# A change to a kernel

A Trainium2 kernel in raw Bass. Each change is traced through the code before it is run; then its result is given, and at the end why.

## The inputs

From the reference program:

~~~python
kernel_name = 'mk_prb_d1_jaxref_r8_58ccf2'
_drawn_inputs = setup_inputs
def setup_inputs(seed: int=0):
    np.random.seed(seed)
    _w = jnp.asarray
    def _L0_attn_setup():
        import jax, jax.numpy as jnp
        import numpy as np
        B, S, D = (2, 256, 256)
        N_HEADS, N_KV_HEADS = (16, 4)
        HEAD_DIM = D // N_HEADS
        def _apply_rope(xh, positions):
            Dh = xh.shape[-1]
            half = Dh // 2
            freqs = 1.0 / 10000.0 ** (jnp.arange(half, dtype=jnp.float32) / half)
            angles = positions[:, None].astype(jnp.float32) * freqs[None, :]
            cos, sin = (jnp.cos(angles), jnp.sin(angles))
            xp = xh.reshape(*xh.shape[:-1], half, 2)
            x0, x1 = (xp[..., 0], xp[..., 1])
            r0 = x0 * cos - x1 * sin
            r1 = x0 * sin + x1 * cos
            return jnp.stack([r0, r1], axis=-1).reshape(xh.shape)
        key = jax.random.key(seed)
        ks = jax.random.split(key, 5)
        x = jax.random.normal(ks[0], (B, S, D), dtype=jnp.float32)
        W_q = jax.random.normal(ks[1], (D, D), dtype=jnp.float32) * 0.02
        W_k = jax.random.normal(ks[2], (D, N_KV_HEADS * HEAD_DIM), dtype=jnp.float32) * 0.02
        W_v = jax.random.normal(ks[3], (D, N_KV_HEADS * HEAD_DIM), dtype=jnp.float32) * 0.02
        W_o = jax.random.normal(ks[4], (D, D), dtype=jnp.float32) * 0.02
        return {'x': x, 'W_q': W_q, 'W_k': W_k, 'W_v': W_v, 'W_o': W_o}
    _L0_attn_in = _L0_attn_setup()
    def _L0_ffn_setup():
        import jax, jax.numpy as jnp
        import numpy as np
        NUM_EXPERTS = 8
        TOP_K = 2
        HIDDEN = 256
        INTER = 256
        SWIGLU_LIMIT = 7.0
        BATCH, SEQ = (4, 256)
        key = jax.random.key(seed)
        k0, k1, k2, k3, k4 = jax.random.split(key, 5)
        x = jax.random.normal(k0, (BATCH, SEQ, HIDDEN), jnp.float32)
        Wr = jax.random.normal(k1, (HIDDEN, NUM_EXPERTS), jnp.float32) * 0.02
        Wg = jax.random.normal(k2, (NUM_EXPERTS, HIDDEN, INTER), jnp.float32) * 0.02
        Wu = jax.random.normal(k3, (NUM_EXPERTS, HIDDEN, INTER), jnp.float32) * 0.02
        Wd = jax.random.normal(k4, (NUM_EXPERTS, INTER, HIDDEN), jnp.float32) * 0.02
        return {'hidden_states': x, 'Wr': Wr, 'Wg': Wg, 'Wu': Wu, 'Wd': Wd}
    _L0_ffn_in = _L0_ffn_setup()
    _d = {'L0_attn_x': _L0_attn_in['x'], 'L0_attn_W_q': _L0_attn_in['W_q'], 'L0_attn_W_k': _L0_attn_in['W_k'], 'L0_attn_W_v': _L0_attn_in['W_v'], 'L0_attn_W_o': _L0_attn_in['W_o'], 'L0_ffn_Wr': _L0_ffn_in['Wr'], 'L0_ffn_Wg': _L0_ffn_in['Wg'], 'L0_ffn_Wu': _L0_ffn_in['Wu'], 'L0_ffn_Wd': _L0_ffn_in['Wd']}
    _x0 = _d['L0_attn_x']
    _d['L0_attn_x'] = jax.random.normal(jax.random.fold_in(jax.random.key(seed), 1), (2, 1024, 256), dtype=_x0.dtype)
    del _x0
    return _d
def setup_inputs(seed=0):
    import zlib
    import numpy as np
    out = dict(_drawn_inputs(seed))
    spreads = {}
    factors = {'L0_attn_W_q': 8.0,
     'L0_attn_W_k': 8.0,
     'L0_attn_W_v': 8.0,
     'L0_attn_W_o': 8.0,
     'L0_ffn_Wr': 5.458,
     'L0_ffn_Wg': 4.736,
     'L0_ffn_Wu': 4.683,
     'L0_ffn_Wd': 4.686}
    for name, (base, spread) in spreads.items():
        noise = np.random.default_rng([zlib.crc32(name.encode()), seed]).standard_normal(out[name].shape)
        drawn = base * np.exp(spread * noise) if base else spread * noise
        out[name] = jnp.asarray(drawn.astype(out[name].dtype))
    for name, factor in factors.items():
        out[name] = (out[name] * factor).astype(out[name].dtype)
    return out
~~~

## The kernel

This version passes the check below. Parts that the changes do not touch are left out, as marked.

~~~python
import math
from contextlib import ExitStack
import numpy as np
import concourse.bass as bass
from concourse import mybir
F32 = mybir.dt.float32
F32R = mybir.dt.float32r
I32 = mybir.dt.int32
U32 = mybir.dt.uint32
ALU = mybir.AluOpType
ACT = mybir.ActivationFunctionType
X_AXIS = mybir.AxisListType.X
P = 128
HD = 16
LN_EPS = 1e-5
CLAMP = 7.0
FAR = 3.0e38
def build(nc, x, w_q, w_k, w_v, w_o, w_r, w_g, w_u, w_d, cos_t, sin_t, out):
    B, S, D = x.shape
    C = D // P
    NH = w_q.shape[1] // HD
    KV = w_k.shape[1] // HD
    R = NH // KV
    E, _, F = w_g.shape
    NT = B * S // P
    ST_T = S // P
    G = B * KV
    HALF = S // 2
    KT = S // P
    QT = HALF // P
    TB = 4
    STACK = 4 * HD
    AUG = STACK + 2
    SLOTS = 2 * NT + E
    NA = R * QT * 2
    TURN = 4
    NI = NA + 1
# ... lines 38 to 41 left out
    q_hl = nc.dram_tensor("q_hl", [B, NH, 2 * HD, S], F32, kind="Internal").ap()
    k_st = nc.dram_tensor("k_st", [B, KV, STACK, S], F32, kind="Internal").ap()
    rows_in = nc.dram_tensor("rows_in", [SLOTS * P, D], F32, kind="Internal").ap()
    rows_out = nc.dram_tensor("rows_out", [SLOTS * P, D], F32, kind="Internal").ap()
    with ExitStack() as ctx:
        def sb(name, shape, dt=F32):
            return ctx.enter_context(nc.sbuf_tensor(name, shape, dt))
        def sem(name):
            return ctx.enter_context(nc.semaphore(name))
        big = sb("big", [P, E * C * 3 * F])
        wgu = big[:, 0:E * C * 2 * F].rearrange("p (e c n) -> p e c n", e=E, c=C)
        wdn = big[:, E * C * 2 * F:].rearrange("p (e c n) -> p e c n", e=E, c=C)
        attn_t = big[:, 0:KV * B * S].rearrange("p (k t) -> p k t", k=KV)
        probs = [big[:, KV * B * S + i * R * HALF:KV * B * S + (i + 1) * R * HALF]
                 .rearrange("p (r q) -> p r q", r=R) for i in range(2)]
        xs = sb("xs", [P, NT, D])
        xn = sb("xn", [P, NT, D])
        xn_t = [sb(f"xn_t{k}", [P, C, HALF]) for k in range(2 * B)]
        wqk = sb("wqk", [P, C, (NH + KV) * HD])
        wvr = sb("wvr", [P, C, KV * HD + E])
        wo_s = sb("wo_s", [P, KV, D])
        cos_s = sb("cos_s", [P, S])
        sin_s = sb("sin_s", [P, S])
        rope_a = [sb(f"rope_a{m}", [P, HALF]) for m in range(3)]
        rope_b = [sb(f"rope_b{m}", [P, HALF]) for m in range(3)]
        rope_hi = [sb(f"rope_hi{m}", [P, HALF], F32R) for m in range(3)]
        rope_lo = [sb(f"rope_lo{m}", [P, HALF], F32R) for m in range(3)]
        stats = [sb(f"stats{h}", [P, TB, 6]) for h in range(2)]
        mean_var = [sb(f"mean_var{h}", [P, TB, 2]) for h in range(2)]
# ... lines 71 to 99 left out
        spare = xn[:, :, :].rearrange("p t d -> p (t d)")
        def in_spare(n, width):
            return spare[:, n * width:(n + 1) * width]
        rows = [in_spare(i, D) for i in range(4)]
        rows_t = [in_spare(4 + i, D).rearrange("p (c n) -> p c n", c=C) for i in range(2)]
        act_g = [in_spare(6 + i, F) for i in range(2)]
        act_h = [in_spare(8 + i, F) for i in range(2)]
        act_t = [in_spare(10 + i, F).rearrange("p (c n) -> p c n", c=C) for i in range(2)]
        y_s = [in_spare(12 + i, D) for i in range(4)]
        o_q = in_spare(2, HALF)
        o_n = in_spare(3, HALF)
        o_t = [in_spare(h, HALF) for h in range(2)]
        qa = [sb(f"qa{h}", [P, R, HALF], F32R) for h in range(2)]
        qb = [sb(f"qb{h}", [P, R, HALF], F32R) for h in range(2)]
        ka = [sb(f"ka{p}", [P, S], F32R) for p in range(2)]
        kb = [sb(f"kb{p}", [P, S], F32R) for p in range(2)]
        v_st = [sb(f"v_st{p}", [P, KT, 32]) for p in range(2)]
        mx = [sb(f"mx{h}", [P, R * QT, 2]) for h in range(2)]
        neg_mx = sb("neg_mx", [P, R * QT])
        m_hi = [sb(f"m_hi{h}", [R * QT, P], F32R) for h in range(2)]
        m_lo = [sb(f"m_lo{h}", [R * QT, P], F32R) for h in range(2)]
        rden = sb("rden", [P, HALF // 32])
        y_got = [rope_a[0][:, k * D:(k + 1) * D] for k in range(2)]
        fin = [rope_a[1 + i // 2][:, i % 2 * D:(i % 2 + 1) * D] for i in range(4)]
        bank = [ctx.enter_context(nc.psum_tensor(f"bank{i}", [P, 1024], F32)) for i in range(4)]
        def half_bank(i):
            return bank[i // 2][:, 512 * (i % 2):512 * (i % 2) + 512]
# ... lines 127 to 136 left out
        mx_ps = [half_bank(4), half_bank(5), half_bank(6)]
        o_ps = half_bank(7)
        wo_ps = mx_ps
        x_loaded = [sem(f"x_loaded{k}") for k in range(4)]
        small_loaded = sem("small_loaded")
        wo_loaded = sem("wo_loaded")
        experts_loaded = sem("experts_loaded")
        rows_zeroed = sem("rows_zeroed")
        pool_made = sem("pool_made")
        vec_made = sem("vec_made")
        stacks_padded = sem("stacks_padded")
# ... lines 148 to 197 left out
        divided = sem("divided")
        attn_ready = sem("attn_ready")
        o_t_free = sem("o_t_free")
# ... lines 201 to 203 left out
        wo_ready = sem("wo_ready")
        fin_ready = sem("fin_ready")
        stored = [sem(f"stored{i}") for i in range(4)]
        SHARED = 16
        def shared_with(t):
            n = t - (SLOTS - SHARED)
            return list(range(2 * NA * n // SHARED, 2 * NA * (n + 1) // SHARED))
        def out_tiles(n):
            return (range(0, KT), range(KT, KT + QT), range(KT + QT, NT))[n]
        def uses_before(v):
            return NI * v - 1
        block = ctx.enter_context(nc.Block())
        @block.sync
        def _(sp):
            for k in range(2 * B):
                sp.dma_start(xs[:, k * TB:(k + 1) * TB, :], xt[:, k * TB:(k + 1) * TB, :]).then_inc(x_loaded[k], 16)
            for r in range(R):
                sp.wait_ge(pool_made, 8)
                sp.dma_start(wo_s[32 * r:32 * r + HD, :, :],
                             w_o.rearrange("(r k d) n -> r d k n", r=R, d=HD)[r]).then_inc(wo_loaded, 16)
            sp.dma_start(rows_in.rearrange("(t p) d -> p t d", p=P),
                         zeros[:, :].unsqueeze(1).to_broadcast([P, SLOTS, D])).then_inc(rows_zeroed, 16)
            with sp.Fori(0, E) as e:
                for c in range(C):
                    sp.dma_start(wgu[:, e, c, 0:F], w_g[e, c * P:(c + 1) * P, :]).then_inc(experts_loaded, 16)
# ... lines 229 to 243 left out
            def load_q(dst, done, g, h):
                b, kv = g // KV, g % KV
                src = q_hl[b].rearrange("(r k) d q -> k d r q", k=KV)[kv][:, :, h * HALF:(h + 1) * HALF]
                for j in range(2):
                    sp.dma_start(dst[h][2 * HD * j:2 * HD * (j + 1), :, :].bitcast(F32), src).then_inc(done[h], 16)
            def load_k(dst, done, g, p):
                sp.dma_start(dst[p][0:STACK, :].bitcast(F32), k_st[g // KV, g % KV]).then_inc(done[p], 16)
            def load_m(h):
                for row, part in ((STACK, m_hi), (STACK + 1, m_lo)):
                    sp.dma_start(qb[h][row:row + 1, :, :].rearrange("o r (t c) -> o (r t) c", c=P).bitcast(F32),
                                 part[h][:, :].bitcast(F32)).then_inc(qb_loaded[h], 16)
            def load_rows(t, i):
                sp.dma_start(rows[i][:, :], rows_in[bass.ts(t, P), :]).then_inc(rows_loaded[i], 16)
# ... lines 257 to 278 left out
            def period(g, p, last):
                if not last:
                    load_k(ka, ka_loaded, g + 2, p)
                sp.wait_ge(st_ready, 2 * KT * 2 * g + 1)
                load_k(kb, kb_loaded, g + 1, 1 - p)
                for h in range(2):
                    u = 2 * g + h
                    sp.wait_ge(mx_taken, uses_before(u + 2) + TURN + 1)
                    load_m(1 - h)
                    sp.wait_ge(st_ready, 2 * KT * (u + 1))
                    load_q(qb, qb_loaded, g + 1, h)
                    if not last:
# ... lines 291 to 304 left out
        def _(pool):
            pool.memset(zeros[:, :], 0.0).then_inc(pool_made, 1)
            pool.memset(ident[:, :], 0.0).then_inc(pool_made, 1)
            pool.memset(earlier[:, :], 1.0).then_inc(pool_made, 1)
            pool.memset(ones[:, :], 1.0).then_inc(pool_made, 1)
            pool.memset(wo_s[:, :, :], 0.0).then_inc(pool_made, 1)
            pool.wait_ge(pool_made, 5)
            pool.affine_select(out=ident[:, :], in_=ident[:, :], compare_op=ALU.not_equal, fill=1.0,
                               base=0, pattern=[[-1, P]], channel_multiplier=1).then_inc(pool_made, 1)
            pool.affine_select(out=earlier[:, :], in_=earlier[:, :], compare_op=ALU.is_gt, fill=0.0,
                               base=0, pattern=[[1, P]], channel_multiplier=-1).then_inc(pool_made, 1)
            pool.memset(eps[:, :], LN_EPS).then_inc(pool_made, 1)
            pool.iota(expert_no[:, :, :], pattern=[[0, 2 * NT], [1, E]], base=0, channel_multiplier=0,
                      allow_small_or_imprecise_dtypes=True).then_inc(pool_made, 1)
            pool.iota(limit[:, :, :], pattern=[[0, E], [P, NT]], base=0, channel_multiplier=0,
                      allow_small_or_imprecise_dtypes=True).then_inc(pool_made, 1)
            pool.iota(slot_no[:, :, :], pattern=[[1, SLOTS], [0, E]], base=0, channel_multiplier=0,
                      allow_small_or_imprecise_dtypes=True).then_inc(pool_made, 1)
            for p in range(2):
                pool.memset(v_st[p][:, :, HD + 1:], 0.0).then_inc(pool_made, 1)
                pool.memset(v_st[p][:, :, HD:HD + 1], 1.0).then_inc(pool_made, 1)
            pool.wait_ge(pool_made, 15)
            for n, q in enumerate(qa + qb):
                pool.memset(q[STACK:P, :, :].bitcast(F32), 0.0).then_inc(stacks_padded, 1)
                pool.wait_ge(stacks_padded, n + 1)
            pool.sem_inc(o_t_free, 2)
            pool.wait_ge(places_ready, 1)
            pool.wait_ge(rows_zeroed, 16)
# ... lines 333 to 336 left out
            def store_rows(t, i):
                pool.wait_ge(y_copied, t + 1)
                pool.dma_start(rows_out[bass.ts(t, P), :], y_s[i]).then_inc(y_stored[i], 16)
# ... lines 340 to 342 left out
            def stage_v(g, p):
                pool.tensor_copy(v_st[p][:, :, 0:HD],
                                 v_all[:, (g // KV) * ST_T:(g // KV + 1) * ST_T, (g % KV) * HD:(g % KV + 1) * HD]).then_inc(v_staged, 1)
# ... lines 346 to 351 left out
            def mix_tile(t):
                for k in range(2):
                    pool.indirect_dma_start(
                        out=y_got[k][:, :], out_offset=None, in_=rows_out[:, :],
                        in_offset=bass.IndirectOffsetOnAxis(ap=place_i[:, k * NT + t:k * NT + t + 1], axis=0)
                    ).then_inc(y_gathered, 16)
                pool.wait_ge(y_gathered, 32 * (t + 1))
                for k in range(2):
                    pool.tensor_scalar(y_got[k][:, :], y_got[k][:, :], gate[:, k, t:t + 1], None,
                                       ALU.mult).then_inc(mix, 1)
                pool.wait_ge(mix, 4 * t + 2)
                pool.tensor_tensor(y_got[0][:, :], y_got[0][:, :], y_got[1][:, :], ALU.add).then_inc(mix, 1)
                pool.wait_ge(mix, 4 * t + 3)
                pool.tensor_tensor(xs[:, t, :], xs[:, t, :], y_got[0][:, :], ALU.add).then_inc(mix, 1)
                pool.wait_ge(mix, 4 * t + 4)
            MIX_UNITS = 12
            for u in range(2 * G - 1):
                pool.wait_ge(rden_ready, u + 1)
                pool.tensor_tensor(o_n.rearrange("p (n d) -> p n d", d=32), o_q.rearrange("p (n d) -> p n d", d=32),
                                   rden[:, :].unsqueeze(2).to_broadcast([P, HALF // 32, 32]), ALU.mult).then_inc(divided, 1)
                if u < MIX_UNITS:
                    for t in range(u * NT // MIX_UNITS, (u + 1) * NT // MIX_UNITS):
                        mix_tile(t)
                if u < 2 * G - 2:
                    pool.wait_ge(attn_ready, u + 1)
                    g, q0 = u // 2, (u // 2 // KV) * S + (u % 2) * HALF
                    pool.tensor_copy(attn_t[:, g % KV, q0:q0 + HALF], o_t[u % 2]).then_inc(o_t_free, 1)
                if u % 2 and g < G - 2:
                    pool.wait_ge(products_done, 2 * KT * (g + 1))
                    stage_v(g + 2, g % 2)
        @block.scalar
        def _(act):
            def by_chunk(w):
                return w.rearrange("(c p) n -> p c n", p=P)
            act.dma_start(wvr[:, :, 0:KV * HD], by_chunk(w_v)).then_inc(small_loaded, 16)
            act.dma_start(wvr[:, :, KV * HD:], by_chunk(w_r)).then_inc(small_loaded, 16)
# ... lines 388 to 391 left out
            def copy_columns(k):
                for c in range(C):
                    act.wait_ge(tr_ready, C * k + c + 1)
                    act.activation(xn_t[k][:, c, :], tr_ps[c], ACT.Copy).then_inc(xn_t_ready, 1)
            act.wait_ge(pool_made, 8)
            for k in range(2 * B):
                act.wait_ge(stats_ready, k + 1)
                act.activation(std[k % 2][:, :], mean_var[k % 2][:, :, 1], ACT.Sqrt, bias=eps[:, 0:1]).then_inc(std_ready, 1)
# ... lines 400 to 404 left out
            for k in range(2 * B):
                for m in range(3):
# ... lines 407 to 409 left out
                    act.activation(rope_hi[m][0:rows_m, :], rope_a[m][0:rows_m, :], ACT.Copy).then_inc(hi_ready, 1)
            def expert(t, i, first=False, last=False):
                act.wait_ge(gu_ready, t + 1)
                act.activation(act_g[i], gu_ps[i][:, 0:F], ACT.Silu).then_inc(silu_ready, 1)
                if not first:
                    act.wait_ge(ht_ready, t)
                    act.activation(act_t[1 - i].rearrange("p c n -> p (c n)"), ht_ps[1 - i],
                                   ACT.Copy).then_inc(act_t_ready, 1)
                if not last:
                    act.wait_ge(xt_ready, t + 2)
                    act.activation(rows_t[1 - i].rearrange("p c n -> p (c n)"), xt_ps[1 - i],
                                   ACT.Copy).then_inc(rows_t_ready, 1)
# ... lines 422 to 432 left out
            act.activation(act_t[1].rearrange("p c n -> p (c n)"), ht_ps[1],
                           ACT.Copy).then_inc(act_t_ready, 1)
            def exps(u, first=False):
                for kt in range(KT):
                    s = KT * u + kt
                    if not first or kt >= 2:
                        act.wait_ge(products_done, s - 1)
                    for j in range(2):
                        act.wait_ge(st_ready, 2 * s + j + 1)
                        act.activation(probs[kt % 2][:, 2 * j:2 * j + 2, :].rearrange("p r q -> p (r q)"),
                                       st_ps[j][:, :], ACT.Exp, scale=1.0 / math.sqrt(HD)).then_inc(exp_done, 1)
# ... lines 444 to 447 left out
        def _(dve):
            dve.sem_inc(o_free, 1)
            for b in range(B):
                for h in range(2):
                    k = 2 * b + h
                    t0 = b * ST_T + h * TB
                    N_LN = 2
# ... lines 455 to 479 left out
            def link(ins):
                ins.then_inc(route, 1)
                n_route[0] += 1
                dve.wait_ge(route, n_route[0])
            dve.wait_ge(pool_made, 11)
            dve.wait_ge(vr_taken, 4 * B)
            numbers = expert_no[:, 0:NT, :]
            def pick(lg, k):
                link(nc.vector.tensor_reduce(top[:, k, :], lg[:, :, :], X_AXIS, ALU.max))
                link(nc.vector.tensor_tensor(cand[:, :, :], lg[:, :, :],
                                             top[:, k, :].unsqueeze(2).to_broadcast([P, NT, E]), ALU.is_ge))
                link(nc.vector.scalar_tensor_tensor(cand[:, :, :], cand[:, :, :], -float(E), numbers,
                                                    ALU.mult, ALU.add))
                link(nc.vector.tensor_reduce(choice[:, k, :], cand[:, :, :], X_AXIS, ALU.min))
                link(nc.vector.tensor_scalar(choice[:, k, :], choice[:, k, :], float(E), None, ALU.add))
                link(nc.vector.tensor_tensor(onehot[:, k, :, :], numbers,
                                             choice[:, k, :].unsqueeze(2).to_broadcast([P, NT, E]), ALU.is_equal))
# ... lines 497 to 547 left out
            link(nc.vector.reciprocal(gate[:, 0, :], gate_t[:, 2, :]))
            nc.vector.tensor_tensor(gate[:, 1, :], gate_t[:, 1, :], gate[:, 0, :], ALU.mult).then_inc(gates_ready, 1)
            dve.wait_ge(small_loaded, 16 * 6)
            for k in range(2 * B):
                h = k % 2
                for m in range(3):
# ... lines 554 to 560 left out
                    nc.vector.tensor_tensor(rope_a[m][0:rows_m, :], pj_ps[m][0:rows_m, :],
                                            cos_s[0:rows_m, h * HALF:(h + 1) * HALF], ALU.mult).then_inc(cos_done, 1)
                for m in range(3):
                    rows_m = (P, P, KV * HD)[m]
                    dve.wait_ge(swapped, 3 * k + m + 1)
                    nc.vector.tensor_tensor(rope_b[m][0:rows_m, :], rope_b[m][0:rows_m, :],
                                            sin_s[0:rows_m, h * HALF:(h + 1) * HALF], ALU.mult).then_inc(sin_done, 1)
                for m in range(3):
                    rows_m = (P, P, KV * HD)[m]
# ... lines 570 to 580 left out
            def unit_max(h, a, n):
                i = a + (a >= TURN)
                dve.wait_ge(mx_scored, n + i + 1)
                nc.vector.reduce_max(mx[h][:, a // 2, a % 2:a % 2 + 1], mx_ps[i % 3], axis=X_AXIS).then_inc(mx_taken, 1)
            def join_maxima(h, uses):
                dve.wait_ge(mx_taken, uses)
                nc.vector.tensor_reduce(neg_mx[:, :], mx[h][:, :, :], X_AXIS, ALU.max, negate=True).then_inc(neg_mx_ready, 1)
            def split_maxima(v, h, n, i, sent):
                dve.wait_ge(mx_scored, n + i + 1)
                if sent is not None:
                    dve.wait_ge(qb_loaded[h], sent)
                turned = mx_ps[TURN % 3][0:R * QT, 0:P]
                nc.vector.tensor_copy(m_hi[h][:, :], turned).then_inc(m_hi_ready, 1)
                dve.wait_ge(m_hi_ready, v + 1)
                nc.vector.tensor_tensor(m_lo[h][:, :], turned, m_hi[h][:, :].bitcast(F32), ALU.subtract).then_inc(mx_taken, 1)
            def first_max(n):
                v, a = n // NA, n % NA
                if v:
                    if a == TURN:
                        split_maxima(0, 0, uses_before(1), TURN, None)
                    unit_max(1, a, uses_before(1))
                else:
                    dve.wait_ge(mx_scored, a + 1)
                    nc.vector.reduce_max(mx[0][:, a // 2, a % 2:a % 2 + 1], mx_ps[(a + (a >= TURN)) % 3],
                                         axis=X_AXIS).then_inc(mx_taken, 1)
                if a == NA - 1:
                    join_maxima(v, uses_before(1 + v))
            def expert(t, i):
                dve.wait_ge(silu_ready, t + 1)
                nc.vector.tensor_scalar(act_g[i], act_g[i], CLAMP, -CLAMP, ALU.min, ALU.max).then_inc(clip_done, 1)
                dve.wait_ge(clip_done, t + 1)
                nc.vector.tensor_tensor(act_h[i], gu_ps[i][:, F:2 * F], act_g[i], ALU.mult).then_inc(act_ready, 1)
            def take_y(t, q, i, stores):
                dve.wait_ge(y_ready, t + 1)
                if stores is not None:
                    dve.wait_ge(y_stored[q], stores)
                nc.vector.tensor_copy(y_s[q], y_ps[i]).then_inc(y_copied, 1)
# ... lines 618 to 636 left out
                    first_max(n)
            for t in range(SLOTS - 2, SLOTS):
                take_y(t, t % 4, t % 2, 16 * (SLOTS // 4 - 1))
            def turn_output(u):
                dve.wait_ge(products_done, KT * (u + 1))
                nc.vector.transpose(o_q, o_ps).then_inc(o_free, 1)
                dve.wait_ge(o_free, u + 2)
                nc.vector.reciprocal(rden[:, :], o_q.rearrange("p (n d) -> p n d", d=32)[:, :, HD]).then_inc(rden_ready, 1)
            def turn_back(u, h):
                dve.wait_ge(divided, u + 1)
                dve.wait_ge(o_t_free, u + 1)
                nc.vector.transpose(o_t[h], o_n).then_inc(attn_ready, 1)
            def group(g, first=False):
                for h in range(2):
                    u = 2 * g + h
                    n = uses_before(u + 2)
                    for a in range(NA):
                        if a == TURN:
                            split_maxima(u + 1, 1 - h, n, TURN, None if first and h == 0 else 64 * (g + h))
                        if a == NA - 8 and not (first and h == 0):
                            turn_back(u - 1, 1 - h)
                        unit_max(h, a, n)
                    join_maxima(h, n + NI)
                    turn_output(u)
            group(0, first=True)
            with dve.Fori(1, G - 1) as g:
                group(g)
            u = 2 * G - 2
            split_maxima(u + 1, 1, uses_before(u + 2), 0, 64 * (G - 1))
            turn_back(u - 1, 1)
            def finish(n):
                for t in out_tiles(n):
                    dve.wait_ge(wo_ready, t + 1)
                    if t >= 4:
                        dve.wait_ge(stored[t % 4], 16 * (t // 4))
                    nc.vector.tensor_tensor(fin[t % 4], wo_ps[t % 3][:, 0:D], xs[:, t, :], ALU.add).then_inc(fin_ready, 1)
            dve.wait_ge(mix, 4 * NT)
            finish(0)
            turn_output(u)
            dve.wait_ge(divided, u + 1)
            nc.vector.transpose(attn_t[:, KV - 1, (B - 1) * S:(B - 1) * S + HALF], o_n).then_inc(attn_ready, 1)
            finish(1)
            turn_output(u + 1)
            dve.wait_ge(rden_ready, u + 2)
            nc.vector.tensor_tensor(o_n.rearrange("p (n d) -> p n d", d=32), o_q.rearrange("p (n d) -> p n d", d=32),
                                    rden[:, :].unsqueeze(2).to_broadcast([P, HALF // 32, 32]), ALU.mult).then_inc(divided, 1)
            dve.wait_ge(divided, u + 2)
            nc.vector.transpose(attn_t[:, KV - 1, (B - 1) * S + HALF:B * S], o_n).then_inc(attn_ready, 1)
            finish(2)
        @block.tensor
        def _(pe):
            mm = nc.tensor.matmul
            pe.wait_ge(pool_made, 7)
            def columns(k):
                pe.wait_ge(xn_ready, k + 1)
                for c in range(C):
                    if k:
                        pe.wait_ge(xn_t_ready, C * (k - 1) + c + 1)
                    for j in range(TB):
                        last = nc.tensor.transpose(tr_ps[c][:, j * P:(j + 1) * P],
                                                   xn[:, k * TB + j, c * P:(c + 1) * P], ident[:, :])
                    last.then_inc(tr_ready, 1)
            NV = KV * HD + E
# ... lines 700 to 711 left out
            def queries_keys(k):
                for m in range(3):
                    rows_m = (P, P, KV * HD)[m]
                    if k:
                        pe.wait_ge(swapped, 3 * (k - 1) + m + 1)
                        pe.wait_ge(cos_done, 3 * (k - 1) + m + 1)
                    for c in range(C):
                        last = mm(pj_ps[m][0:rows_m, :], wqk[:, c, m * P:m * P + rows_m], xn_t[k][:, c, :],
                                  start=(c == 0), stop=(c == C - 1))
                    last.then_inc(pj_ready, 1)
# ... lines 722 to 724 left out
            mm(rank_ps[:, 0:2 * NT * E], earlier[:, :], hot, start=True, stop=True)
            mm(total_ps[:, 0:2 * NT * E], ones[:, :], hot, start=True, stop=True).then_inc(counts_ready, 1)
            for k in range(1, 2 * B):
                queries_keys(k)
            def score_max(h, p, a, i, taken):
                r, qt, kh = a // (2 * QT), a // 2 % QT, a % 2
                if taken is not None:
                    pe.wait_ge(mx_taken, taken)
                mm(mx_ps[i % 3], qa[h][:, r, qt * P:(qt + 1) * P], ka[p][:, kh * HALF:(kh + 1) * HALF],
                   start=True, stop=True).then_inc(mx_scored, 1)
            def turn_maxima(v, taken):
                pe.wait_ge(neg_mx_ready, v + 1)
                pe.wait_ge(mx_taken, taken)
                nc.tensor.transpose(mx_ps[TURN % 3][0:R * QT, 0:P], neg_mx[:, :], ident[:, :]).then_inc(mx_scored, 1)
            def first_max(n):
                v, a = n // NA, n % NA
                i = a + (a >= TURN)
                if a == 0:
                    pe.wait_ge(qa_loaded[v], 32)
                if v:
                    if a == TURN:
                        turn_maxima(0, uses_before(1) + TURN - 2)
                    score_max(1, 0, a, i, uses_before(1) + i - 2)
                else:
                    score_max(0, 0, a, i, a - 1 if a >= 2 else None)
            expert_reg = [pe.alloc_register(f"expert{i}") for i in range(4)]
            def load_expert(t, i):
                pe.reg_load(expert_reg[i], slot_ei[0:1, bass.ds(t, 1)])
            def expert_of(i):
                return pe.snap(expert_reg[i], min_val=0, max_val=E - 1)
            def to_columns(t, i):
                for c in range(C):
                    last = nc.tensor.transpose(xt_ps[i % 2][:, c * P:(c + 1) * P], rows[i][:, c * P:(c + 1) * P], ident[:, :])
                last.then_inc(xt_ready, 1)
            def gate_up(t, i):
                e = expert_of(i)
                pe.wait_ge(rows_t_ready, t + 1)
                for c in range(C):
                    last = mm(gu_ps[i % 2][:, :], rows_t[i % 2][:, c, :], wgu[:, e, c, :], start=(c == 0), stop=(c == C - 1))
                last.then_inc(gu_ready, 1)
            def act_columns(t, i, reused=True):
                pe.wait_ge(act_ready, t + 1)
                if reused:
                    pe.wait_ge(act_t_ready, t)
                for c in range(C):
                    last = nc.tensor.transpose(ht_ps[i % 2][:, c * P:(c + 1) * P], act_h[i % 2][:, c * P:(c + 1) * P], ident[:, :])
                last.then_inc(ht_ready, 1)
            def down(t, i, reused):
                e = expert_of(i)
                if reused:
                    pe.wait_ge(y_copied, t)
                pe.wait_ge(act_t_ready, t + 1)
                for c in range(C):
                    last = mm(y_ps[i % 2], act_t[i % 2][:, c, :], wdn[:, e, c, :], start=(c == 0), stop=(c == C - 1))
                last.then_inc(y_ready, 1)
            def expert(t, i, loads, first=False, last=False, beside=()):
                def products(n):
                    for x in n:
                        first_max(x)
# ... lines 784 to 813 left out
            for t in range(SLOTS - 2, SLOTS):
                down(t, t % 4, True)
            def scores(h, p, kt, s, j):
                if s is not None:
                    pe.wait_ge(exp_done, 2 * (s - 1) + j + 1)
                for r in (2 * j, 2 * j + 1):
                    last = mm(st_ps[j][:, (r - 2 * j) * HALF:(r - 2 * j + 1) * HALF],
                              kb[p][:, kt * P:(kt + 1) * P], qb[h][:, r, :], start=True, stop=True)
                last.then_inc(st_ready, 1)
            def values(p, kt, s, u):
                pe.wait_ge(exp_done, 2 * (s + 1))
                if kt == 0:
                    pe.wait_ge(o_free, u + 1)
                for r in range(R):
                    last = mm(o_ps[32 * r:32 * (r + 1), :], v_st[p][:, kt, :], probs[kt % 2][:, r, :],
                              start=(kt == 0), stop=(kt == KT - 1))
                last.then_inc(products_done, 1)
            pe.wait_ge(y_copied, SLOTS)
            pe.wait_ge(kb_loaded[0], 16)
            pe.wait_ge(qb_loaded[0], 64)
            for j in range(2):
                scores(0, 0, 0, None, j)
            def project_tile(t, kvs):
                for kv in kvs:
                    if kv == 0:
                        if t >= 3:
                            pe.wait_ge(fin_ready, t - 2)
                        if t == 0:
                            pe.wait_ge(wo_loaded, 16 * R)
                            pe.wait_ge(o_t_free, 2 + 2 * KV)
                            pe.wait_ge(mx_taken, uses_before(2 * G) + 1)
                        if t == KT:
                            pe.wait_ge(o_t_free, 2 * G)
                    if kv == KV - 1 and t == KT:
                        pe.wait_ge(attn_ready, 2 * G - 1)
                    if kv == KV - 1 and t == KT + QT:
                        pe.wait_ge(attn_ready, 2 * G)
                    last = mm(wo_ps[t % 3][:, 0:D], attn_t[:, kv, t * P:(t + 1) * P], wo_s[:, kv, :],
                              start=(kv == 0), stop=(kv == KV - 1))
                if kvs[-1] == KV - 1:
                    last.then_inc(wo_ready, 1)
            def project(n, kt):
                tiles = out_tiles(n)
                jobs = [(t, kv) for t in tiles for kv in range(KV)]
                for t, kv in jobs[len(jobs) * kt // KT:len(jobs) * (kt + 1) // KT]:
                    project_tile(t, [kv])
            def group(g, p, last):
                for h in range(2):
                    u = 2 * g + h
                    n = uses_before(u + 2)
                    def maximum(a):
                        if not last:
                            if a == TURN:
                                turn_maxima(u + 1, n + TURN - 2)
                            i = a + (a >= TURN)
                            score_max(h, 1 - p, a, i, n + i - 2)
                    for kt in range(KT):
                        s = KT * u + kt
                        if not last and kt == 0:
                            pe.wait_ge(qa_loaded[h], 32 * (g + 2))
                            if h == 0:
                                pe.wait_ge(ka_loaded[1 - p], 16 * ((g - p) // 2 + p) + 16)
                        if last and h == 0 and kt == 0:
                            turn_maxima(u + 1, n)
                        if kt == KT - 1 and h == 0:
                            pe.wait_ge(qb_loaded[1], 64 * (g + 1))
                        if kt == KT - 1 and h == 1 and not last:
                            pe.wait_ge(kb_loaded[1 - p], 16 * ((g - p) // 2 + p) + 16)
                            pe.wait_ge(qb_loaded[0], 64 * (g + 2))
                        for j in range(2):
                            maximum(4 * kt + j)
                            if kt < KT - 1:
                                scores(h, p, kt + 1, s + 1, j)
                            elif h == 0:
                                scores(1, p, 0, s + 1, j)
                            elif not last:
                                scores(0, 1 - p, 0, s + 1, j)
                        maximum(4 * kt + 2)
                        if last:
                            project(h, kt)
                        if h == 0 and kt == 0:
                            pe.wait_ge(v_staged, g + 1)
                        values(p, kt, s, u)
                        maximum(4 * kt + 3)
            with pe.Fori(0, G // 2 - 1) as j:
                for p in range(2):
                    group(2 * j + p, p, False)
            group(G - 2, 0, False)
            group(G - 1, 1, True)
            for t in out_tiles(2):
                project_tile(t, range(KV))
def rope_tables(seq):
    half = HD // 2
    freqs = (np.float32(1.0) / np.power(np.float32(10000.0), np.arange(half, dtype=np.float32) / np.float32(half))).astype(np.float32)
    angles = np.arange(seq, dtype=np.float32)[:, None] * freqs[None, :]
    dims = np.arange(P) % HD
    sign = np.where(dims % 2 == 0, -1.0, 1.0).astype(np.float32)
    cos_t = np.cos(angles)[:, dims // 2].T
    sin_t = np.sin(angles)[:, dims // 2].T * sign[:, None]
    return np.ascontiguousarray(cos_t, np.float32), np.ascontiguousarray(sin_t, np.float32)
NAMES = ["L0_attn_x", "L0_attn_W_q", "L0_attn_W_k", "L0_attn_W_v", "L0_attn_W_o",
         "L0_ffn_Wr", "L0_ffn_Wg", "L0_ffn_Wu", "L0_ffn_Wd"]
def kernel(**inputs):
    import concourse.bacc as bacc
    from concourse.bass_utils import run_bass_kernel_spmd
    nc = bacc.Bacc("TRN2", target_bir_lowering=False, num_devices=1)
    arrays = {f"in_{n}": np.ascontiguousarray(inputs[n]) for n in NAMES}
    seq = arrays["in_L0_attn_x"].shape[1]
    arrays["rope_cos"], arrays["rope_sin"] = rope_tables(seq)
    args = [nc.dram_tensor(n, a.shape, F32, kind="ExternalInput").ap() for n, a in arrays.items()]
    out = nc.dram_tensor("out", arrays["in_L0_attn_x"].shape, F32, kind="ExternalOutput").ap()
    build(nc, *args, out)
    r = run_bass_kernel_spmd(nc, [arrays], core_ids=[0])
    return r.results[0]["out"]
~~~

## The check

Each version is built for the chip and then run in the instruction-level simulator with its race detector on. The run must end, and the outputs must be finite and agree with the reference within bounds. A version can fail by a data race, a semaphore race, a deadlock, NaN or inf, wrong values, a read of memory that it has not written, or a refusal by the build. The simulator fills memory that was never written with NaN and refuses most reads of bytes that still belong to an earlier tile.

## Change 1, to the kernel above

~~~diff
--- before.py
+++ after.py
@@ -51,15 +51,16 @@
         big = sb("big", [P, E * C * 3 * F])
         wgu = big[:, 0:E * C * 2 * F].rearrange("p (e c n) -> p e c n", e=E, c=C)
         wdn = big[:, E * C * 2 * F:].rearrange("p (e c n) -> p e c n", e=E, c=C)
-        attn_t = big[:, 0:KV * B * S].rearrange("p (k t) -> p k t", k=KV)
-        probs = [big[:, KV * B * S + i * R * HALF:KV * B * S + (i + 1) * R * HALF]
+        KC = KV // 2
+        attn_t = big[:, 0:KC * B * S].rearrange("p (c t) -> p c t", c=KC)
+        probs = [big[:, KC * B * S + i * R * HALF:KC * B * S + (i + 1) * R * HALF]
                  .rearrange("p (r q) -> p r q", r=R) for i in range(2)]
         xs = sb("xs", [P, NT, D])
         xn = sb("xn", [P, NT, D])
         xn_t = [sb(f"xn_t{k}", [P, C, HALF]) for k in range(2 * B)]
         wqk = sb("wqk", [P, C, (NH + KV) * HD])
         wvr = sb("wvr", [P, C, KV * HD + E])
-        wo_s = sb("wo_s", [P, KV, D])
+        wo_s = sb("wo_s", [P, KV // 2, D])
         cos_s = sb("cos_s", [P, S])
         sin_s = sb("sin_s", [P, S])
         rope_a = [sb(f"rope_a{m}", [P, HALF]) for m in range(3)]
@@ -107,7 +108,7 @@
         act_t = [in_spare(10 + i, F).rearrange("p (c n) -> p c n", c=C) for i in range(2)]
         y_s = [in_spare(12 + i, D) for i in range(4)]
         o_q = in_spare(2, HALF)
-        o_n = in_spare(3, HALF)
+        o_n = [in_spare(3 + h, HALF) for h in range(2)]
         o_t = [in_spare(h, HALF) for h in range(2)]
         qa = [sb(f"qa{h}", [P, R, HALF], F32R) for h in range(2)]
         qb = [sb(f"qb{h}", [P, R, HALF], F32R) for h in range(2)]
@@ -137,6 +138,8 @@
         mx_ps = [half_bank(4), half_bank(5), half_bank(6)]
         o_ps = half_bank(7)
         wo_ps = mx_ps
+        def side(o, s):
+            return o.rearrange("p (n d) -> p n d", d=32)[:, :, HD * s:HD * (s + 1)]
         x_loaded = [sem(f"x_loaded{k}") for k in range(4)]
         small_loaded = sem("small_loaded")
         wo_loaded = sem("wo_loaded")
@@ -217,10 +220,11 @@
         def _(sp):
             for k in range(2 * B):
                 sp.dma_start(xs[:, k * TB:(k + 1) * TB, :], xt[:, k * TB:(k + 1) * TB, :]).then_inc(x_loaded[k], 16)
+            wo_rows = w_o.rearrange("(r c s d) n -> r s d c n", r=R, s=2, d=HD)
             for r in range(R):
-                sp.wait_ge(pool_made, 8)
-                sp.dma_start(wo_s[32 * r:32 * r + HD, :, :],
-                             w_o.rearrange("(r k d) n -> r d k n", r=R, d=HD)[r]).then_inc(wo_loaded, 16)
+                for s in range(2):
+                    sp.dma_start(wo_s[32 * r + HD * s:32 * r + HD * (s + 1), :, :], wo_rows[r, s]).then_inc(wo_loaded, 16)
+            sp.wait_ge(pool_made, 7)
             sp.dma_start(rows_in.rearrange("(t p) d -> p t d", p=P),
                          zeros[:, :].unsqueeze(1).to_broadcast([P, SLOTS, D])).then_inc(rows_zeroed, 16)
             with sp.Fori(0, E) as e:
@@ -307,8 +311,7 @@
             pool.memset(ident[:, :], 0.0).then_inc(pool_made, 1)
             pool.memset(earlier[:, :], 1.0).then_inc(pool_made, 1)
             pool.memset(ones[:, :], 1.0).then_inc(pool_made, 1)
-            pool.memset(wo_s[:, :, :], 0.0).then_inc(pool_made, 1)
-            pool.wait_ge(pool_made, 5)
+            pool.wait_ge(pool_made, 4)
             pool.affine_select(out=ident[:, :], in_=ident[:, :], compare_op=ALU.not_equal, fill=1.0,
                                base=0, pattern=[[-1, P]], channel_multiplier=1).then_inc(pool_made, 1)
             pool.affine_select(out=earlier[:, :], in_=earlier[:, :], compare_op=ALU.is_gt, fill=0.0,
@@ -323,7 +326,7 @@
             for p in range(2):
                 pool.memset(v_st[p][:, :, HD + 1:], 0.0).then_inc(pool_made, 1)
                 pool.memset(v_st[p][:, :, HD:HD + 1], 1.0).then_inc(pool_made, 1)
-            pool.wait_ge(pool_made, 15)
+            pool.wait_ge(pool_made, 14)
             for n, q in enumerate(qa + qb):
                 pool.memset(q[STACK:P, :, :].bitcast(F32), 0.0).then_inc(stacks_padded, 1)
                 pool.wait_ge(stacks_padded, n + 1)
@@ -366,17 +369,20 @@
                 pool.wait_ge(mix, 4 * t + 4)
             MIX_UNITS = 12
             for u in range(2 * G - 1):
+                g, h = u // 2, u % 2
                 pool.wait_ge(rden_ready, u + 1)
-                pool.tensor_tensor(o_n.rearrange("p (n d) -> p n d", d=32), o_q.rearrange("p (n d) -> p n d", d=32),
-                                   rden[:, :].unsqueeze(2).to_broadcast([P, HALF // 32, 32]), ALU.mult).then_inc(divided, 1)
+                if g % 2 == 0 and g:
+                    pool.wait_ge(attn_ready, g - 1 + h)
+                pool.tensor_tensor(side(o_n[h], g % 2), side(o_q, 0),
+                                   rden[:, :].unsqueeze(2).to_broadcast([P, HALF // 32, HD]), ALU.mult).then_inc(divided, 1)
                 if u < MIX_UNITS:
                     for t in range(u * NT // MIX_UNITS, (u + 1) * NT // MIX_UNITS):
                         mix_tile(t)
-                if u < 2 * G - 2:
-                    pool.wait_ge(attn_ready, u + 1)
-                    g, q0 = u // 2, (u // 2 // KV) * S + (u % 2) * HALF
-                    pool.tensor_copy(attn_t[:, g % KV, q0:q0 + HALF], o_t[u % 2]).then_inc(o_t_free, 1)
-                if u % 2 and g < G - 2:
+                if g % 2 and g < G - 1:
+                    pool.wait_ge(attn_ready, g + h)
+                    q0 = g // KV * S + h * HALF
+                    pool.tensor_copy(attn_t[:, g % KV // 2, q0:q0 + HALF], o_t[h]).then_inc(o_t_free, 1)
+                if h and g < G - 2:
                     pool.wait_ge(products_done, 2 * KT * (g + 1))
                     stage_v(g + 2, g % 2)
         @block.scalar
@@ -393,7 +399,7 @@
                 for c in range(C):
                     act.wait_ge(tr_ready, C * k + c + 1)
                     act.activation(xn_t[k][:, c, :], tr_ps[c], ACT.Copy).then_inc(xn_t_ready, 1)
-            act.wait_ge(pool_made, 8)
+            act.wait_ge(pool_made, 7)
             for k in range(2 * B):
                 act.wait_ge(stats_ready, k + 1)
                 act.activation(std[k % 2][:, :], mean_var[k % 2][:, :, 1], ACT.Sqrt, bias=eps[:, 0:1]).then_inc(std_ready, 1)
@@ -481,7 +487,7 @@
                 ins.then_inc(route, 1)
                 n_route[0] += 1
                 dve.wait_ge(route, n_route[0])
-            dve.wait_ge(pool_made, 11)
+            dve.wait_ge(pool_made, 10)
             dve.wait_ge(vr_taken, 4 * B)
             numbers = expert_no[:, 0:NT, :]
             def pick(lg, k):
@@ -637,33 +643,37 @@
                     first_max(n)
             for t in range(SLOTS - 2, SLOTS):
                 take_y(t, t % 4, t % 2, 16 * (SLOTS // 4 - 1))
-            def turn_output(u):
+            def turn_output(u, first=False):
                 dve.wait_ge(products_done, KT * (u + 1))
+                if not first:
+                    dve.wait_ge(divided, u)
                 nc.vector.transpose(o_q, o_ps).then_inc(o_free, 1)
                 dve.wait_ge(o_free, u + 2)
                 nc.vector.reciprocal(rden[:, :], o_q.rearrange("p (n d) -> p n d", d=32)[:, :, HD]).then_inc(rden_ready, 1)
-            def turn_back(u, h):
-                dve.wait_ge(divided, u + 1)
-                dve.wait_ge(o_t_free, u + 1)
-                nc.vector.transpose(o_t[h], o_n).then_inc(attn_ready, 1)
-            def group(g, first=False):
+            def turn_back(g, h):
+                dve.wait_ge(divided, 2 * g + h + 1)
+                dve.wait_ge(o_t_free, g + h)
+                nc.vector.transpose(o_t[h], o_n[h]).then_inc(attn_ready, 1)
+            def group(g, p, first=False):
                 for h in range(2):
                     u = 2 * g + h
                     n = uses_before(u + 2)
                     for a in range(NA):
                         if a == TURN:
                             split_maxima(u + 1, 1 - h, n, TURN, None if first and h == 0 else 64 * (g + h))
-                        if a == NA - 8 and not (first and h == 0):
-                            turn_back(u - 1, 1 - h)
+                        if a == NA - 8 and p == h and not (first and h == 0):
+                            turn_back(g - 1 + h, 1 - h)
                         unit_max(h, a, n)
                     join_maxima(h, n + NI)
-                    turn_output(u)
-            group(0, first=True)
-            with dve.Fori(1, G - 1) as g:
-                group(g)
+                    turn_output(u, first and h == 0)
+            group(0, 0, first=True)
+            group(1, 1)
+            with dve.Fori(1, G // 2 - 1) as j:
+                for p in range(2):
+                    group(2 * j + p, p)
+            group(G - 2, 0)
             u = 2 * G - 2
             split_maxima(u + 1, 1, uses_before(u + 2), 0, 64 * (G - 1))
-            turn_back(u - 1, 1)
             def finish(n):
                 for t in out_tiles(n):
                     dve.wait_ge(wo_ready, t + 1)
@@ -674,19 +684,19 @@
             finish(0)
             turn_output(u)
             dve.wait_ge(divided, u + 1)
-            nc.vector.transpose(attn_t[:, KV - 1, (B - 1) * S:(B - 1) * S + HALF], o_n).then_inc(attn_ready, 1)
+            nc.vector.transpose(attn_t[:, KC - 1, (B - 1) * S:(B - 1) * S + HALF], o_n[0]).then_inc(attn_ready, 1)
             finish(1)
             turn_output(u + 1)
             dve.wait_ge(rden_ready, u + 2)
-            nc.vector.tensor_tensor(o_n.rearrange("p (n d) -> p n d", d=32), o_q.rearrange("p (n d) -> p n d", d=32),
-                                    rden[:, :].unsqueeze(2).to_broadcast([P, HALF // 32, 32]), ALU.mult).then_inc(divided, 1)
+            nc.vector.tensor_tensor(side(o_n[1], 1), side(o_q, 0),
+                                    rden[:, :].unsqueeze(2).to_broadcast([P, HALF // 32, HD]), ALU.mult).then_inc(divided, 1)
             dve.wait_ge(divided, u + 2)
-            nc.vector.transpose(attn_t[:, KV - 1, (B - 1) * S + HALF:B * S], o_n).then_inc(attn_ready, 1)
+            nc.vector.transpose(attn_t[:, KC - 1, (B - 1) * S + HALF:B * S], o_n[1]).then_inc(attn_ready, 1)
             finish(2)
         @block.tensor
         def _(pe):
             mm = nc.tensor.matmul
-            pe.wait_ge(pool_made, 7)
+            pe.wait_ge(pool_made, 6)
             def columns(k):
                 pe.wait_ge(xn_ready, k + 1)
                 for c in range(C):
@@ -833,30 +843,27 @@
             pe.wait_ge(qb_loaded[0], 64)
             for j in range(2):
                 scores(0, 0, 0, None, j)
-            def project_tile(t, kvs):
-                for kv in kvs:
-                    if kv == 0:
+            def project_tile(t, chunks):
+                for c in chunks:
+                    if c == 0:
                         if t >= 3:
                             pe.wait_ge(fin_ready, t - 2)
                         if t == 0:
-                            pe.wait_ge(wo_loaded, 16 * R)
-                            pe.wait_ge(o_t_free, 2 + 2 * KV)
+                            pe.wait_ge(wo_loaded, 16 * 2 * R)
+                            pe.wait_ge(o_t_free, 2 + 2 * (G - 2) // 2)
                             pe.wait_ge(mx_taken, uses_before(2 * G) + 1)
-                        if t == KT:
-                            pe.wait_ge(o_t_free, 2 * G)
-                    if kv == KV - 1 and t == KT:
-                        pe.wait_ge(attn_ready, 2 * G - 1)
-                    if kv == KV - 1 and t == KT + QT:
-                        pe.wait_ge(attn_ready, 2 * G)
-                    last = mm(wo_ps[t % 3][:, 0:D], attn_t[:, kv, t * P:(t + 1) * P], wo_s[:, kv, :],
-                              start=(kv == 0), stop=(kv == KV - 1))
-                if kvs[-1] == KV - 1:
+                    if c == KC - 1 and t == KT:
+                        pe.wait_ge(attn_ready, G - 1)
+                    if c == KC - 1 and t == KT + QT:
+                        pe.wait_ge(attn_ready, G)
+                    last = mm(wo_ps[t % 3][:, 0:D], attn_t[:, c, t * P:(t + 1) * P], wo_s[:, c, :],
+                              start=(c == 0), stop=(c == KC - 1))
+                if chunks[-1] == KC - 1:
                     last.then_inc(wo_ready, 1)
             def project(n, kt):
-                tiles = out_tiles(n)
-                jobs = [(t, kv) for t in tiles for kv in range(KV)]
-                for t, kv in jobs[len(jobs) * kt // KT:len(jobs) * (kt + 1) // KT]:
-                    project_tile(t, [kv])
+                jobs = [(t, c) for t in out_tiles(n) for c in range(KC)]
+                for t, c in jobs[len(jobs) * kt // KT:len(jobs) * (kt + 1) // KT]:
+                    project_tile(t, [c])
             def group(g, p, last):
                 for h in range(2):
                     u = 2 * g + h
@@ -901,7 +908,7 @@
             group(G - 2, 0, False)
             group(G - 1, 1, True)
             for t in out_tiles(2):
-                project_tile(t, range(KV))
+                project_tile(t, range(KC))
 def rope_tables(seq):
     half = HD // 2
     freqs = (np.float32(1.0) / np.power(np.float32(10000.0), np.arange(half, dtype=np.float32) / np.float32(half))).astype(np.float32)
~~~

### Trace

1. Hunks in order.
- `attn_t` becomes `[P, KC=2, 2048]` in `big` columns 0..4096, and `probs` moves to 4096..8192. `wo_s` becomes `[P, 2, D]`.
- `o_n` becomes two tiles, `in_spare(3)` and `in_spare(4)`. The helper `side` picks 16 of every 32 columns.
- SP: eight `wo_s` loads with no wait in front, then a `pool_made` wait of 7.
- Pool: the `wo_s` memset goes and the counts drop by one. The unit loop writes one side of `o_n[h]`, waits on `attn_ready` in a new pattern, and copies `o_t` for odd g only.
- ACT, DVE and PE `pool_made` waits: 7, 10, 6.
- DVE: `turn_output` waits on `divided`; `turn_back(g, h)` runs once per pair of groups for each h; the loop is by pairs; the tail uses `o_n[0]` and `o_n[1]`.
- PE: `project_tile` loops over two chunks with new wait values.

2. Constants: S=1024, KV=4, R=4, G=8, HALF=512, KT=8, QT=4, NT=16, SLOTS=40, NA=32, E=8, F=256.

3. Does `wo_s` still match the heads? A row of `w_o` is 64r+32c+16s+d, so kv = 2c+s. It lands on partition 32r+16s+d, chunk c. On the other side, `side(o_n[h], g % 2)` puts group g at columns 16(g%2)+d of each 32-block, and the 32x32 block transpose sends these to partition 32r+16(g%2)+d. The copy target is chunk `g % KV // 2`: g=1→0, 3→1, 5→0, and g=7 goes to KC-1=1. The two agree.

4. Is any of `wo_s` unwritten now that its memset is gone? The loads cover partitions 32r+16s .. +16 for four r and two s: all 128, both chunks, every column. They write `[16, 2, 256]` from `[16, 2, 256]`. No engine writes `wo_s`, so they need no wait. PE waits `16 * 2 * R` = 128 = 8 loads of 16, the full total, so no partial DMA completion can meet it.

5. `pool_made`: four memsets → 4, two `affine_select` → 6, eps → 7, three iotas → 10, four `v_st` memsets → 14. SP's 7 covers `zeros`; ACT's 7 covers `eps`; DVE's 10 covers the iotas; PE's 6 covers `ident` and `earlier`; Pool's 4 and 14 fit. Any wait on it in left-out lines cannot be checked.

6. Aliases in `big`. `wgu` is 0..8192 and `wdn` 8192..12288, so `probs` now lies over the gate/up weights of experts 4..7. Could ACT write there while PE reads? ACT's `exps` waits `st_ready`, which PE raises only after `pe.wait_ge(y_copied, SLOTS)`; every `gate_up` feeds a later `down`, so all are finished. `attn_t` in 0..4096 is written later still and is disjoint from `probs`, which end at 8192 < 12288. Closed.

7. Aliases in `spare`. `o_n[1]` is columns 2048..2560, the old `act_h[0]` and `act_h[1]`. Its first write is Pool u=1, behind `rden_ready` 2, behind `products_done` 16, which PE reaches after its last `act_h` transpose; DVE wrote `act_h` earlier than it raised `rden_ready`. `act_t` starts at 2560. Closed.

8. `attn_ready` values. `turn_back(g, h)` fires where `p == h`: group 1 h=1 gives `turn_back(1, 0)` → 1; group 2 h=0 gives `turn_back(1, 1)` → 2; group 3 h=1 → 3; group 4 h=0 → 4; group 5 h=1 → 5; group 6 h=0 → 6. The tail gives 7 and 8. So the value is g+h for odd g. Pool's copy waits exactly `g + h`.

9. Is `o_n[h]` overwritten while a transpose reads it? Even g>0 waits `attn_ready` g-1+h, the value of `turn_back(g-1, h)`: u=4 waits 1, u=5 waits 2, u=12 waits 5, u=13 waits 6. Odd g writes the other side after that even wait in Pool's order. Are both sides written before the transpose? `turn_back(1, 0)` waits `divided` 3, which is Pool u=2; side 0 came from u=0. Yes.

10. `o_t_free` starts at 2; copy (g, h) raises it to g+h+2. `turn_back(3, 0)` waits 3, the copy of (1, 0); `turn_back(5, 1)` waits 6, the copy of (3, 1); (1, 0) and (1, 1) wait 1 and 2, met at the start. Each `o_t[h]` is free when rewritten.

11. The old per-unit `turn_back` also kept `turn_output` from overwriting `o_q` and `rden` under Pool. Is that lost for units without one? `dve.wait_ge(divided, u)` replaces it: u=1 waits 1, u=14 waits 14, u=15 waits 15. Only u=0 skips it, with no earlier Pool reader of that pair.

12. Deadlock. At u=2 Pool raises `divided` 3, then waits `attn_ready` 1. DVE, in unit 3, reaches `turn_back(1, 0)` at a=24, needing only `divided` 3, and raises it; then Pool goes on and `turn_output(3)` waits `divided` 3, already there. At u=3 Pool waits 2, raised in unit 4 before `turn_output(4)`; `stage_v(3, 1)` follows its copy, needing only `products_done` 32 from PE's unit 3. PE needs that staging (`v_staged` 4) at unit 6, and DVE's unit 4 maxima come from PE's unit 4, so no circle forms. At u=4 and u=5 the needed values 1 and 2 are raised in units 3 and 4. DVE's Fori(1, 3) runs groups 2..5 and group 6 follows: groups 0..6, as before.

13. Tail. Pool's last u=14 is g=7 h=0, with no copy; it writes side 1 of `o_n[0]`, side 0 being from u=12. DVE waits `divided` 15, transposes into chunk 1, → 7. `turn_output(15)`, then DVE waits `rden_ready` 16, writes side 1 of `o_n[1]` (side 0 from u=13), raises `divided` to 16 and waits for it before the transpose, as the Trainium skill's Vector engine page requires for a same-engine read after write. The two incrementers of `divided` are ordered by DVE's wait of 15.

14. PE projection. `2 + 2 * (G - 2) // 2` = 2+6 = 8, the final `o_t_free`, reached by the copy of (5, 1). It covers batch 0 entirely and chunk 0 of batch 1. Tile 8 chunk 1 waits 7, tile 12 chunk 1 waits 8. `project(0, kt)` does two jobs per kt, `project(1, kt)` one. Tile 8 chunk 1 falls at unit 15 kt=1 and needs DVE's `turn_output(14)`, behind `products_done` 120 and `finish(0)`, whose eight tiles PE has issued in unit 14. No circle.

15. PSUM groups: a tile's start and stop matmuls go to `wo_ps[t % 3]`, with `values` in half bank 7 and `scores` in other banks between; the Trainium skill's PSUM page limits clearing to the bank and quadrants written. `fin_ready` t-2 still precedes reuse.

16. Operand legality: the Pool product takes SBUF `[128, 16, 16]` in both inputs and output, and no PSUM. The DVE transposes are 128x512 fp32, whole 32-blocks.

17. Forecast. Left-out parts of `expert`, `period` and setup cannot be judged, and nothing printed depends on the removed names. The riskiest new access is the write into `o_n[h]` at even g against the earlier transpose, closed by `pool.wait_ge(attn_ready, g - 1 + h)`; next is the `o_q` overwrite, closed by `dve.wait_ge(divided, u)`. The version should pass.

Verdict before the run: it passes the check (chance of passing: 88 in 100).

### Result

The version passed the check.

## Why change 1 passed

A near version failed with a data race:

~~~text
RaceCondition: Single-core race (core 0)
READ(big) without proper synchronization with prior op WRITE(big) which is DVE instruction #902, but this READ is only synchronized with DVE instructions through #900.
Prior Instruction I-3053 : DVE StreamTranspose wait:S[divided]>=15 out=[dt.float32@big_set+3072:[[12288, 128], [1, 512]]] in=[dt.float32@xn_set+1536:[[4096, 128], [1, 512]]]  update:S[attn_ready]++1
[cut]
~~~

From that version to this one:

~~~diff
--- before.py
+++ after.py
@@ -662,5 +662,5 @@
                         if a == TURN:
                             split_maxima(u + 1, 1 - h, n, TURN, None if first and h == 0 else 64 * (g + h))
-                        if a == NA - 8 and p != h and not (first and h == 0):
+                        if a == NA - 8 and p == h and not (first and h == 0):
                             turn_back(g - 1 + h, 1 - h)
                         unit_max(h, a, n)
~~~

The count of `attn_ready` is where this change could most easily break. A `turn_back` must run once both sides of `o_n[h]` are full, so only for odd groups. `p == h` with `turn_back(g - 1 + h, 1 - h)` gives (1,0), (1,1), (3,0), (3,1), (5,0), (5,1): six increments before the tail. The tail's two transposes make 7 and 8, which `pe.wait_ge(attn_ready, G - 1)` and `pe.wait_ge(attn_ready, G)` wait for.

With `p != h` the calls are (0,0), (0,1), (2,0), (2,1), (4,0), (4,1), (6,0): seven before the tail. PE's wait for 7 is then met without the tail transpose. The message names that transpose: DVE I-3053, waiting `divided` >= 15, reads `xn_set+1536`, which is `o_n[0]`, and writes `big_set+3072`, which is chunk 1 of `attn_t`, batch 1, first half. The unsynchronised READ(big) is likely PE's matmul on tile 8, chunk 1; the message is cut before naming it.

The deciding rule comes from the code and the message: a count wait orders a read only after the increments that must precede that count. The same near version would also transpose even groups before side 1 is filled; no run shows that separately.

The trace in hindsight. The forecast was right. Step 8 decided it by listing the `turn_back` calls and reaching 6 before the tail; steps 13 and 14 tie 7 and 8 to the tail transposes and PE's waits. Step 15's "`scores` in other banks" rests on the left-out definition of `st_ps`, and step 5 leaves unseen `pool_made` waits open. The simulator pass settles, for the simulator, the doubts over `o_n` reuse, the `divided` wait in `turn_output`, the `wo_s` loads and the circle between Pool and DVE. It settles nothing about a chip, which was not run.

To carry over. When a change makes a producer step run once per pair of loop trips, list every trip that fires and the semaphore value it raises, then check that each fixed wait in the tail names the increment of the write it needs.
